# A change to a kernel

A Trainium2 kernel in Tile for eight cores. Each change is traced through the code before it is run; then its result is given, and at the end why.

## The reference

~~~python
import numpy as np
import jax
import jax.numpy as jnp
def _softmax(x, axis=-1):
    return jax.nn.softmax(x, axis=axis)
def _gelu(x):
    return jax.nn.gelu(x, approximate=True)
def _silu(x):
    return jax.nn.silu(x)
def _sigmoid(x):
    return jax.nn.sigmoid(x)
def _layernorm(x, axis=-1, eps=1e-05):
    m = jnp.mean(x, axis=axis, keepdims=True)
    v = jnp.var(x, axis=axis, keepdims=True)
    return (x - m) / jnp.sqrt(v + eps)
def _scatter_add(tgt, idx, src, axis=0):
    return tgt.at[idx].add(src)
def _segment_sum(src, seg, n):
    return jax.ops.segment_sum(src, seg, n)
kernel_name = 'mk_flamingo_gated_d1_seqx_r4_7b8cae'
def setup_float32(seed: int=0):
    np.random.seed(seed)
    _w = jnp.asarray
    def _rec_inputs():
        import jax
        import jax.numpy as jnp
        _rk = jax.random.key(0)
        x = 7.22e-05 + 1 * jax.random.normal(jax.random.fold_in(_rk, 1), (4, 512, 512), jnp.float32)
        _lenS = 512 - jax.random.randint(jax.random.fold_in(_rk, 7), (4,), 0, max(1, 512 // 4) + 1, jnp.int32)
        _lenS2 = 512 - jax.random.randint(jax.random.fold_in(_rk, 8), (4,), 0, max(1, 512 // 4) + 1, jnp.int32)
        _ctx_1024P = jax.random.normal(jax.random.fold_in(_rk, 11), (4, 16, 256), jnp.float32)
        _ctx_1024c = jax.random.dirichlet(jax.random.fold_in(_rk, 511), 0.3 * jnp.ones((16,), jnp.float32), (4, 512))
        _ctx_1024t = jnp.einsum('bsk,bkd->bsd', _ctx_1024c, _ctx_1024P)
        _ctx_1024t = _ctx_1024t * jax.lax.rsqrt(jnp.mean(jnp.square(_ctx_1024t)) + 1e-12) * 0.953939
        ctx_1024 = 2.81802e-05 + 1.00001 * (_ctx_1024t + 0.3 * jax.random.normal(jax.random.fold_in(_rk, 611), (4, 512, 256), jnp.float32))
        _g = jax.random.normal(jax.random.fold_in(_rk, 9001), (2, 1), jnp.float32)
        _g = jnp.sign(_g) * jnp.maximum(jnp.abs(_g), 1.0) + (_g == 0) * 1.0
        g_xattn = _g[0]
        g_ffn = _g[1]
        return (x, ctx_1024, g_xattn, g_ffn)
    x, ctx_1024, g_xattn, g_ffn = _rec_inputs()
    def _L0_xattn_setup():
        import jax, jax.numpy as jnp
        import numpy as np
        key = jax.random.key(0)
        ks = jax.random.split(key, 6)
        B, L, N, C, D = (8, 128, 512, 256, 128)
        return {'teacher_logits': jax.random.normal(ks[0], (B, L, N), dtype=jnp.float32), 'teacher_features': jax.random.normal(ks[1], (B, N, C), dtype=jnp.float32), 'Wq': jax.random.normal(ks[2], (D, C), dtype=jnp.float32) * (1.0 / np.sqrt(C)), 'bq': jnp.zeros((D,), dtype=jnp.float32), 'Wk': jax.random.normal(ks[3], (D, C), dtype=jnp.float32) * (1.0 / np.sqrt(C)), 'bk': jnp.zeros((D,), dtype=jnp.float32)}
    _L0_xattn_all = _L0_xattn_setup()
    _L0_xattn_in = {k: v for k, v in _L0_xattn_all.items() if k in ('Wq', 'bq', 'Wk', 'bk')}
    del _L0_xattn_all
    def _L0_ffn_setup():
        import jax, jax.numpy as jnp
        import numpy as np
        D_IN = 512
        D_OUT = 512
        EPS = 1e-05
        key = jax.random.key(0)
        k_x, k_w = jax.random.split(key)
        x = jax.random.normal(k_x, (8, 512, D_IN), dtype=jnp.float32)
        weight = jax.random.normal(k_w, (D_OUT, D_IN), dtype=jnp.float32)
        gamma = jnp.ones((D_OUT,), dtype=jnp.float32)
        beta = jnp.zeros((D_OUT,), dtype=jnp.float32)
        ln_weight = jnp.ones((D_IN,), dtype=jnp.float32)
        ln_bias = jnp.zeros((D_IN,), dtype=jnp.float32)
        return {'x': x, 'weight': weight, 'gamma': gamma, 'beta': beta, 'ln_weight': ln_weight, 'ln_bias': ln_bias}
    _L0_ffn_all = _L0_ffn_setup()
    _L0_ffn_in = {k: v for k, v in _L0_ffn_all.items() if k in ('weight', 'gamma', 'beta', 'ln_weight', 'ln_bias')}
    del _L0_ffn_all
    return {'x': x, 'ctx_1024': ctx_1024, 'g_xattn': g_xattn, 'g_ffn': g_ffn, 'L0_xattn_Wq': _L0_xattn_in['Wq'], 'L0_xattn_bq': _L0_xattn_in['bq'], 'L0_xattn_Wk': _L0_xattn_in['Wk'], 'L0_xattn_bk': _L0_xattn_in['bk'], 'L0_ffn_weight': _L0_ffn_in['weight'], 'L0_ffn_gamma': _L0_ffn_in['gamma'], 'L0_ffn_beta': _L0_ffn_in['beta'], 'L0_ffn_ln_weight': _L0_ffn_in['ln_weight'], 'L0_ffn_ln_bias': _L0_ffn_in['ln_bias']}
def reference_float32(x, ctx_1024, g_xattn, g_ffn, L0_xattn_Wq, L0_xattn_bq, L0_xattn_Wk, L0_xattn_bk, L0_ffn_weight, L0_ffn_gamma, L0_ffn_beta, L0_ffn_ln_weight, L0_ffn_ln_bias):
    import jax
    import jax.numpy as jnp
    def _L0_xattn_ref(teacher_logits, teacher_features, Wq, bq, Wk, bk):
        import jax, jax.numpy as jnp
        import numpy as np
        query = jnp.einsum('bnc,dc->bnd', teacher_features, Wq) + bq
        key = jnp.einsum('bnc,dc->bnd', teacher_features, Wk) + bk
        energy = jnp.einsum('bnd,bmd->bnm', query, key)
        attention = jax.nn.softmax(energy, axis=-1)
        x_m = jnp.einsum('bln,bmn->blm', teacher_logits, attention)
        return x_m
    def _L0_ffn_ref(x, weight, gamma, beta, ln_weight, ln_bias):
        import jax, jax.numpy as jnp
        import numpy as np
        D_IN = 512
        D_OUT = 512
        EPS = 1e-05
        mean = jnp.mean(x, axis=-1, keepdims=True)
        var = jnp.mean(jnp.square(x - mean), axis=-1, keepdims=True)
        xn = (x - mean) * jax.lax.rsqrt(var + EPS) * ln_weight + ln_bias
        quant_w = jnp.sign(weight)
        scale = jnp.max(jnp.abs(weight))
        out = jnp.einsum('bsk,ok->bso', xn, quant_w)
        return out * scale * gamma + beta
    x = x + jnp.tanh(g_xattn[0]) * _L0_xattn_ref(_layernorm(x, axis=-1), ctx_1024, L0_xattn_Wq, L0_xattn_bq, L0_xattn_Wk, L0_xattn_bk)
    x = x + jnp.tanh(g_ffn[0]) * _L0_ffn_ref(_layernorm(x, axis=-1), L0_ffn_weight, L0_ffn_gamma, L0_ffn_beta, L0_ffn_ln_weight, L0_ffn_ln_bias)
    return x
_drawn_inputs = setup_float32
def setup_float32(seed=0):
    import zlib
    import numpy as np
    out = dict(_drawn_inputs(seed))
    spreads = {'L0_xattn_bq': (0.0, 0.1),
     'L0_xattn_bk': (0.0, 0.1),
     'L0_ffn_gamma': (1.0, 0.2),
     'L0_ffn_beta': (0.0, 0.1),
     'L0_ffn_ln_weight': (1.0, 0.2),
     'L0_ffn_ln_bias': (0.0, 0.1)}
    factors = {}
    for name, (base, spread) in spreads.items():
        noise = np.random.default_rng([zlib.crc32(name.encode()), seed]).standard_normal(out[name].shape)
        drawn = base * np.exp(spread * noise) if base else spread * noise
        out[name] = jnp.asarray(drawn.astype(out[name].dtype))
    for name, factor in factors.items():
        out[name] = (out[name] * factor).astype(out[name].dtype)
    return out
def setup_inputs():
    return {k: jnp.asarray(v).astype(jnp.bfloat16) for k, v in setup_float32(0).items()}
def reference(**inputs):
    out = reference_float32(**{k: v.astype(jnp.float32) for k, v in inputs.items()})
    return jax.tree.map(lambda v: v.astype(jnp.bfloat16), out)
~~~

## The kernel

This version passes the check below. Lines that stand in the diff are not repeated here, as marked.

~~~python
# ... lines 1 to 91 stand in the diff
            nc.scalar.activation(
                out=p_sb[:, i, :], in_=pe[:], func=ACT.Exp, bias=nmax[:, i : i + 1], accum_out=ssum[:, i : i + 1]
            )
            nc.vector.reciprocal(rsum[:, i : i + 1], ssum[:, i : i + 1])
# ... lines 96 to 277 stand in the diff
~~~

## The check

Each version is built for the chip and then run in the instruction-level simulator with its race detector on. The run must end, and the outputs must be finite and agree with the reference within bounds. A version can fail by a data race, a semaphore race, a deadlock, NaN or inf, wrong values, a read of memory that it has not written, or a refusal by the build. The simulator fills memory that was never written with NaN and refuses most reads of bytes that still belong to an earlier tile. Tile gives a tile its slot at its first write; tiles of one tag take their slots in the order in which the code first writes them, while other ready work may be reordered; a deadlock over slots is found when the kernel is built.

## Change 1, to the kernel above

~~~diff
--- before.py
+++ after.py
@@ -1,91 +1,151 @@
+from contextlib import ExitStack
 import concourse.bass as bass
-import concourse.tile as tile
 from concourse import mybir
+from concourse.kernels.custom_comms.operand import get_peer_info
 from concourse.libnrt import PhysicalAddress
-from concourse.masks import make_identity
 from concourse.replica_groups import logical_to_physical_core_id
-from concourse.kernels.custom_comms.operand import get_peer_info
 F32 = mybir.dt.float32
 BF = mybir.dt.bfloat16
 ACT = mybir.ActivationFunctionType
 ALU = mybir.AluOpType
 AX = mybir.AxisListType
+ET = mybir.EngineType
 P = 128
+EPS = 1e-5
+SLAB = 520
 def input_shard_spec():
     return {
         "x": (("core_a", "core_b"), "hbm", None),
         "ctx_1024": (("core_a", "core_b"), None, None),
+        "L0_ffn_weight": (("core_b", "hbm"), None),
+        "L0_ffn_gamma": (("core_b", "hbm"),),
     }
+def bits(m):
+    return bin(m).count("1")
+def four(mask, k):
+    assert mask == 0xFFFF
+    return 0xF << (4 * k)
+class Arm:
+    def __init__(self, arm):
+        self.r = arm.logical % 8
+        self.h = self.r % 2
+        base = arm.logical - self.r
+        self.pas = [PhysicalAddress.from_phys(logical_to_physical_core_id(base + q)) for q in range(8)]
+        self.pa = arm.pa
+    def to(self, q):
+        return get_peer_info(self.pa, self.pas[q])
+    def mask(self, src, dst):
+        return get_peer_info(self.pas[src], self.pas[dst]).peer_dma_mask
 def kernel(tc, ins, outs):
     nc = tc.nc
-    x = ins["x"]
-    ctx = ins["ctx_1024"]
-    W = ins["L0_ffn_weight"]
+    x = ins["x"][0]
+    ctx = ins["ctx_1024"][0]
     out = outs[0]
-    from contextlib import ExitStack
     with ExitStack() as es:
         sb = es.enter_context(tc.sbuf_pool(name="sb", bufs=1))
         ps = es.enter_context(tc.psum_pool(name="ps", bufs=8))
-        def pst(dt=F32, shape=None):
+        def pst(shape=None, dt=F32):
             return ps.tile(shape or [P, 512], dt, name="pt", tag="pt")
-        ctx_sb = sb.tile([P, 4, 256], BF, name="ctx_sb")
-        wq_sb = sb.tile([P, 256], BF, name="wq_sb")
-        wk_sb = sb.tile([P, 256], BF, name="wk_sb")
-        x_sb = sb.tile([P, 2, 512], BF, name="x_sb")
-        w_sb = sb.tile([P, 4, 512], BF, name="w_sb")
-        bq_sb = sb.tile([P, 1], BF, name="bq_sb")
-        bk_sb = sb.tile([P, 1], BF, name="bk_sb")
-        gam = sb.tile([P, 4], BF, name="gam")
-        bet = sb.tile([P, 4], BF, name="bet")
-        lnw_bc = sb.tile([P, 512], BF, name="lnw_bc")
-        lnb_bc = sb.tile([P, 512], BF, name="lnb_bc")
-        g2 = sb.tile([P, 2], BF, name="g2")
-        nc.sync.dma_start(out=ctx_sb[:], in_=ctx[0].rearrange("(p j) c -> p j c", j=4))
-        nc.scalar.dma_start(out=wq_sb[:], in_=ins["L0_xattn_Wq"][:, :])
-        nc.scalar.dma_start(out=wk_sb[:], in_=ins["L0_xattn_Wk"][:, :])
-        nc.sync.dma_start(out=x_sb[:], in_=x[0].rearrange("(p j) c -> p j c", j=2))
-        nc.scalar.dma_start(out=bq_sb[:], in_=ins["L0_xattn_bq"][:].rearrange("(p o) -> p o", o=1))
-        nc.scalar.dma_start(out=bk_sb[:], in_=ins["L0_xattn_bk"][:].rearrange("(p o) -> p o", o=1))
+        def t(shape, dt, name):
+            return sb.tile(shape, dt, name=name)
+        ctx_sb = t([P, 4, 256], BF, "ctx_sb")
+        wq_sb = t([P, 256], BF, "wq_sb")
+        wk_sb = t([P, 256], BF, "wk_sb")
+        x_sb = t([P, 2, 512], BF, "x_sb")
+        w_sb = t([P, 512], BF, "w_sb")
+        bq_sb = t([P, 1], BF, "bq_sb")
+        bk_sb = t([P, 1], BF, "bk_sb")
+        gam = t([P, 1], BF, "gam")
+        lnr = t([8, P], BF, "lnr")
+        ber = t([1, 512], BF, "ber")
+        g2 = t([P, 2], BF, "g2")
+        nc.scalar.preload_act_table(ACT.Exp)
+        zero = t([P, 512], BF, "zero")
+        nc.vector.memset(zero[:], 0.0)
+        ident = t([P, P], BF, "ident")
+        nc.gpsimd.memset(ident[:], 0.0)
+        nc.gpsimd.affine_select(
+            out=ident[:], in_=ident[:], compare_op=ALU.not_equal, fill=1.0, base=0,
+            pattern=[[-1, P]], channel_multiplier=1,
+        )
+        nc.gpsimd.dma_start(out=wk_sb[:], in_=ins["L0_xattn_Wk"][:, :])
+        nc.gpsimd.dma_start(out=bk_sb[:], in_=ins["L0_xattn_bk"][:].rearrange("(p o) -> p o", o=1))
+        nc.gpsimd.dma_start(out=bq_sb[:], in_=ins["L0_xattn_bq"][:].rearrange("(p o) -> p o", o=1))
         nc.gpsimd.dma_start(out=g2[:, 0:1], in_=ins["g_xattn"][:].partition_broadcast(P))
         nc.gpsimd.dma_start(out=g2[:, 1:2], in_=ins["g_ffn"][:].partition_broadcast(P))
-        nc.sync.dma_start(out=w_sb[:], in_=W.rearrange("(p j) k -> p j k", j=4))
-        nc.gpsimd.dma_start(out=gam[:], in_=ins["L0_ffn_gamma"][:].rearrange("(p j) -> p j", j=4))
-        nc.gpsimd.dma_start(out=bet[:], in_=ins["L0_ffn_beta"][:].rearrange("(p j) -> p j", j=4))
-        nc.sync.dma_start(out=lnw_bc[:], in_=ins["L0_ffn_ln_weight"][:].partition_broadcast(P))
-        nc.sync.dma_start(out=lnb_bc[:], in_=ins["L0_ffn_ln_bias"][:].partition_broadcast(P))
-        ident = sb.tile([P, P], BF, name="ident")
-        make_identity(nc, ident[:])
-        ones_row = sb.tile([1, P], BF, name="ones_row")
-        nc.gpsimd.memset(ones_row[:], 1.0)
-        mhalf = sb.tile([P, 2], F32, name="mhalf")
-        nc.gpsimd.memset(mhalf[:], -0.5)
-        tg = sb.tile([P, 2], F32, name="tg")
-        nc.scalar.activation(out=tg[:], in_=g2[:], func=ACT.Tanh)
-        wT = sb.tile([P, 4, P], BF, name="wT")
-        pw = pst(BF, [P, 4, P])
-        for i, w in enumerate((wq_sb, wk_sb)):
+        nc.gpsimd.dma_start(out=gam[:], in_=ins["L0_ffn_gamma"][:].rearrange("(p o) -> p o", o=1))
+        for a in tc.SwitchCoreId([ET.SP], n=128):
+            h = Arm(a).h
+            hs = (h, 1 - h)
+            for s in range(2):
+                nc.sync.dma_start(
+                    out=ctx_sb[:, 2 * s : 2 * s + 2],
+                    in_=ctx[hs[s] * 256 : hs[s] * 256 + 256, :].rearrange("(j p) c -> p j c", p=P),
+                )
+            nc.sync.dma_start(out=wq_sb[:], in_=ins["L0_xattn_Wq"][:, :])
+            for s in range(2):
+                nc.sync.dma_start(
+                    out=x_sb[:, :, s * 256 : s * 256 + 256],
+                    in_=x[:, hs[s] * 256 : hs[s] * 256 + 256].rearrange("(i p) c -> p i c", p=P),
+                )
+            nc.sync.dma_start(out=w_sb[:], in_=ins["L0_ffn_weight"][:, :])
+            for k, nm in enumerate(("L0_ffn_ln_weight", "L0_ffn_ln_bias")):
+                for s in range(2):
+                    nc.sync.dma_start(
+                        out=lnr[4 * k + 2 * s : 4 * k + 2 * s + 2, :],
+                        in_=ins[nm][hs[s] * 256 : hs[s] * 256 + 256].rearrange("(c p) -> c p", p=P),
+                    )
+            for s in range(2):
+                nc.sync.dma_start(
+                    out=ber[:, s * 256 : s * 256 + 256],
+                    in_=ins["L0_ffn_beta"][hs[s] * 256 : hs[s] * 256 + 256].rearrange("(o c) -> o c", o=1),
+                )
+        ones_b = t([P, P], BF, "ones_b")
+        nc.vector.memset(ones_b[:], 1.0)
+        mhalf = t([P, 1], F32, "mhalf")
+        nc.vector.memset(mhalf[:], -0.5)
+        warm = pst()
+        for _ in range(5):
+            nc.tensor.matmul(warm[:], lhsT=zero[:, :P], rhs=zero[:], start=True, stop=True)
+        slab = t([P, SLAB], BF, "slab")
+        WT = t([P, 4, SLAB], BF, "WT")
+        aown = [t([P, 4, P], BF, f"aown{i}") for i in range(2)]
+        aoth = [t([P, 4, P], BF, f"aoth{i}") for i in range(2)]
+        mine = [t([P, 512], BF, f"mine{i}") for i in range(2)]
+        gath = [[t([P, 512], BF, f"gath{i}_{q}") for q in range(8)] for i in range(2)]
+        shared = [WT[:], aoth[0][:], aoth[1][:]] + [gath[i][q][:] for i in range(2) for q in range(1, 8)]
+        cc = es.enter_context(tc.collective(replica_groups=[list(range(8))], shared_outs=shared, sems=17))
+        sW, sA, sO = cc.sems[0], cc.sems[1:3], cc.sems[3:]
+        ctxT = t([P, 2, 4, P], BF, "ctxT")
+        for s in range(2):
+            pc = pst([P, 2, 2, P], BF)
             for c in range(2):
-                nc.tensor.transpose(pw[:, 2 * i + c, :], w[:, c * P : (c + 1) * P], ident[:])
-        nc.vector.tensor_copy(wT[:], pw[:])
-        ctxT = sb.tile([P, 2, 4, P], BF, name="ctxT")
+                for j in range(2):
+                    nc.tensor.transpose(pc[:, c, j, :], ctx_sb[:, 2 * s + j, c * P : (c + 1) * P], ident[:])
+            (nc.vector.tensor_copy if s == 0 else nc.scalar.copy)(ctxT[:, :, 2 * s : 2 * s + 2], pc[:])
+        wT = t([P, 4, P], BF, "wT")
+        for i, w in enumerate((wk_sb, wq_sb)):
+            pw = pst([P, 2, P], BF)
+            for c in range(2):
+                nc.tensor.transpose(pw[:, c, :], w[:, c * P : (c + 1) * P], ident[:])
+            (nc.vector.tensor_copy if i == 0 else nc.scalar.copy)(wT[:, 2 * i : 2 * i + 2], pw[:])
+        kT = t([P, 512], BF, "kT")
+        qT = t([P, 256], BF, "qT")
+        pk = pst()
         for c in range(2):
-            pc = pst(BF, [P, 4, P])
-            for j in range(4):
-                nc.tensor.transpose(pc[:, j, :], ctx_sb[:, j, c * P : (c + 1) * P], ident[:])
-            nc.vector.tensor_copy(ctxT[:, c], pc[:])
-        qT = sb.tile([P, 512], BF, name="qT")
-        kT = sb.tile([P, 512], BF, name="kT")
-        for i, (dst, b) in enumerate(((qT, bq_sb), (kT, bk_sb))):
-            pq = pst()
-            for c in range(2):
-                nc.tensor.matmul(pq[:], lhsT=wT[:, 2 * i + c, :], rhs=ctxT[:, c], start=c == 0, stop=c == 1)
-            nc.vector.tensor_scalar(out=dst[:], in0=pq[:], scalar1=b[:, 0:1], scalar2=None, op0=ALU.add)
-        p_sb = sb.tile([P, 4, 512], BF, name="p_sb")
-        nmax = sb.tile([P, 4], F32, name="nmax")
-        ssum = sb.tile([P, 4], F32, name="ssum")
-        rsum = sb.tile([P, 4], F32, name="rsum")
-        diag = sb.tile([P, 4, P], BF, name="diag")
-        for i in range(4):
+            nc.tensor.matmul(pk[:], lhsT=wT[:, c, :], rhs=ctxT[:, c], start=c == 0, stop=c == 1)
+        pq = pst([P, 256])
+        for c in range(2):
+            nc.tensor.matmul(pq[:], lhsT=wT[:, 2 + c, :], rhs=ctxT[:, c, 0:2], start=c == 0, stop=c == 1)
+        nc.vector.tensor_scalar(out=kT[:], in0=pk[:], scalar1=bk_sb[:, 0:1], scalar2=None, op0=ALU.add)
+        nc.scalar.activation(out=qT[:], in_=pq[:], func=ACT.Identity, bias=bq_sb[:, 0:1])
+        p_sb = t([P, 2, 512], BF, "p_sb")
+        nmax = t([P, 2], F32, "nmax")
+        ssum = t([P, 2], F32, "ssum")
+        rsum = t([P, 2], F32, "rsum")
+        diag = t([P, 2, P], BF, "diag")
+        tg = t([P, 2], F32, "tg")
+        for i in range(2):
             pe = pst()
             nc.tensor.matmul(pe[:], lhsT=qT[:, i * P : (i + 1) * P], rhs=kT[:], start=True, stop=True)
             nc.vector.tensor_reduce(out=nmax[:, i : i + 1], in_=pe[:], axis=AX.X, op=ALU.max, negate=True)
@@ -96,182 +156,225 @@
             nc.vector.tensor_scalar(
                 out=diag[:, i, :], in0=ident[:], scalar1=rsum[:, i : i + 1], scalar2=None, op0=ALU.mult
             )
-        xc = sb.tile([P, 2, 512], BF, name="xc")
-        xs = sb.tile([P, 2, 512], BF, name="xs")
-        xsT = sb.tile([P, 4, 2, P], BF, name="xsT")
-        st = sb.tile([P, 2, 6], F32, name="st")
-        mv = sb.tile([P, 2, 2], F32, name="mv")
-        rs = sb.tile([P, 2], F32, name="rs")
+            pa = pst([P, 4, P])
+            for c in range(4):
+                nc.tensor.matmul(
+                    pa[:, c, :], lhsT=p_sb[:, i, c * P : (c + 1) * P], rhs=diag[:, i], start=True, stop=True
+                )
+            (nc.scalar.copy if i == 0 else nc.vector.tensor_copy)(aown[i][:], pa[:])
+        att = aown + aoth
+        nc.scalar.activation(out=tg[:], in_=g2[:], func=ACT.Tanh)
+        xc = t([P, 2, 512], BF, "xc")
+        xs = t([P, 2, 512], BF, "xs")
+        xsT = [t([P, 4, P], BF, f"xsT{i}") for i in range(2)]
+        st = t([P, 2, 6], F32, "st")
+        mv = t([P, 2, 2], F32, "mv")
+        ve = t([P, 2], F32, "ve")
+        rs = t([P, 2], F32, "rs")
         for i in range(2):
             nc.vector.bn_stats(st[:, i], x_sb[:, i])
             nc.vector.bn_aggr(mv[:, i], st[:, i])
-        ve = sb.tile([P, 2], F32, name="ve")
-        nc.vector.tensor_scalar(out=ve[:], in0=mv[:, :, 1], scalar1=1e-5, scalar2=None, op0=ALU.add)
-        nc.gpsimd.tensor_tensor(out=rs[:], in0=ve[:], in1=mhalf[:], op=ALU.pow)
-        nc.vector.tensor_scalar(out=rs[:], in0=rs[:], scalar1=tg[:, 0:1], scalar2=None, op0=ALU.mult)
-        for i in range(2):
+            nc.vector.tensor_scalar(
+                out=ve[:, i : i + 1], in0=mv[:, i, 1:2], scalar1=EPS, scalar2=None, op0=ALU.add
+            )
+            nc.gpsimd.tensor_tensor(out=rs[:, i : i + 1], in0=ve[:, i : i + 1], in1=mhalf[:], op=ALU.pow)
+            nc.vector.tensor_scalar(
+                out=rs[:, i : i + 1], in0=rs[:, i : i + 1], scalar1=tg[:, 0:1], scalar2=None, op0=ALU.mult
+            )
             nc.vector.tensor_scalar(
                 out=xc[:, i], in0=x_sb[:, i], scalar1=mv[:, i, 0:1], scalar2=None, op0=ALU.subtract
             )
             nc.vector.tensor_scalar(
-                out=xs[:, i],
-                in0=x_sb[:, i],
-                scalar1=mv[:, i, 0:1],
-                scalar2=rs[:, i : i + 1],
-                op0=ALU.subtract,
-                op1=ALU.mult,
-            )
-        pxt = pst(BF, [P, 4, 2, P])
+                out=xs[:, i], in0=x_sb[:, i], scalar1=mv[:, i, 0:1], scalar2=rs[:, i : i + 1],
+                op0=ALU.subtract, op1=ALU.mult,
+            )
+            px = pst([P, 4, P], BF)
+            for c in range(4):
+                nc.tensor.transpose(px[:, c, :], xs[:, i, c * P : (c + 1) * P], ident[:])
+            nc.vector.tensor_copy(xsT[i][:], px[:])
+        sg = t([P, 512], BF, "sg")
+        gs = t([P, 1], F32, "gs")
+        gdiag = t([P, P], BF, "gdiag")
+        nc.scalar.activation(out=sg[:], in_=w_sb[:], func=ACT.Sign)
+        nc.gpsimd.tensor_tensor(out=gs[:], in0=gam[:], in1=tg[:, 1:2], op=ALU.mult)
+        nc.gpsimd.tensor_scalar(
+            out=gdiag[:], in0=ident[:], scalar1=gs[:, 0:1], scalar2=1.0, op0=ALU.mult, op1=ALU.mult
+        )
+        wmax = t([P, 1], F32, "wmax")
+        nc.vector.tensor_reduce(out=wmax[:], in_=w_sb[:], axis=AX.X, op=ALU.max, apply_absolute_value=True)
+        nc.vector.memset(slab[:, 512:SLAB], 0.0)
+        nc.vector.tensor_copy(slab[:, 512:513], wmax[:])
+        pf = pst([P, 4, P])
         for c in range(4):
-            for i in range(2):
-                nc.tensor.transpose(pxt[:, c, i, :], xs[:, i].rearrange("l (p j) -> l j p", j=4)[:, c, :], ident[:])
-        nc.vector.tensor_copy(xsT[:], pxt[:])
-        wmax = sb.tile([P, 1], F32, name="wmax")
-        nc.vector.tensor_reduce(
-            out=wmax[:], in_=w_sb[:].rearrange("p j k -> p (j k)"), axis=AX.X, op=ALU.max, apply_absolute_value=True
-        )
-        wmaxb = sb.tile([P, 1], BF, name="wmaxb")
-        nc.vector.tensor_copy(wmaxb[:], wmax[:])
-        pm = pst(BF, [1, P])
-        nc.tensor.transpose(pm[:], wmaxb[:], ident[:])
-        wm1 = sb.tile([1, 1], BF, name="wm1")
-        nc.vector.tensor_reduce(out=wm1[:], in_=pm[:], axis=AX.X, op=ALU.max)
-        pm2 = pst(F32, [P, 1])
-        nc.tensor.matmul(pm2[:], lhsT=ones_row[:], rhs=wm1[:], start=True, stop=True)
-        sc = sb.tile([P, 1], F32, name="sc")
-        nc.vector.tensor_scalar(out=sc[:], in0=pm2[:], scalar1=tg[:, 1:2], scalar2=None, op0=ALU.mult)
-        gs = sb.tile([P, 4], F32, name="gs")
-        nc.vector.tensor_scalar(out=gs[:], in0=gam[:], scalar1=sc[:, 0:1], scalar2=None, op0=ALU.mult)
-        sg = sb.tile([P, 4, 512], BF, name="sg")
-        nc.scalar.activation(out=sg[:], in_=w_sb[:], func=ACT.Sign)
-        sl = sb.tile([P, 4, 512], BF, name="sl")
-        scr = sb.tile([P, 4, 512], BF, name="scr")
-        cs = sb.tile([P, 4], F32, name="cs")
-        bl = sb.tile([P, 4], F32, name="bl")
-        gdiag = sb.tile([P, 4, P], BF, name="gdiag")
-        slc = sb.tile([P, 4, 512], BF, name="slc")
-        for j in range(4):
-            nc.vector.scalar_tensor_tensor(
-                out=sl[:, j], in0=sg[:, j], scalar=1.0, in1=lnw_bc[:], op0=ALU.mult, op1=ALU.mult,
-                accum_out=cs[:, j : j + 1],
-            )
-            nc.vector.scalar_tensor_tensor(
-                out=scr[:, j], in0=sg[:, j], scalar=1.0, in1=lnb_bc[:], op0=ALU.mult, op1=ALU.mult,
-                accum_out=bl[:, j : j + 1],
-            )
-        nc.vector.tensor_scalar(out=cs[:], in0=cs[:], scalar1=1.0 / 512, scalar2=None, op0=ALU.mult)
-        for j in range(4):
-            nc.vector.tensor_scalar(
-                out=slc[:, j], in0=sl[:, j], scalar1=cs[:, j : j + 1], scalar2=None, op0=ALU.subtract
-            )
-            nc.gpsimd.tensor_scalar(
-                out=gdiag[:, j], in0=ident[:], scalar1=gs[:, j : j + 1],
-                scalar2=float((1 + 1e-5) ** -0.5), op0=ALU.mult, op1=ALU.mult,
-            )
-        wfT = sb.tile([P, 4, 512], BF, name="wfT")
-        for c in range(4):
-            pf = pst()
-            pv = pf[:].rearrange("k (p j) -> k j p", j=4)
-            for j in range(4):
-                nc.tensor.matmul(
-                    pv[:, j, :], lhsT=slc[:, j, c * P : (c + 1) * P], rhs=gdiag[:, j], start=True, stop=True
-                )
-            nc.scalar.copy(wfT[:, c], pf[:])
-        bcol = sb.tile([P, 4], F32, name="bcol")
-        bt2 = sb.tile([P, 4], F32, name="bt2")
-        bhl = sb.tile([P, 4, 2], BF, name="bhl")
-        nc.vector.tensor_tensor(out=bcol[:], in0=bl[:], in1=gs[:], op=ALU.mult)
-        nc.vector.tensor_scalar(out=bt2[:], in0=bet[:], scalar1=tg[:, 1:2], scalar2=None, op0=ALU.mult)
-        nc.vector.tensor_tensor(out=bcol[:], in0=bcol[:], in1=bt2[:], op=ALU.add)
-        nc.vector.tensor_copy(bhl[:, :, 0], bcol[:])
-        nc.vector.tensor_tensor(out=bhl[:, :, 1], in0=bcol[:], in1=bhl[:, :, 0], op=ALU.subtract)
-        pb = pst(F32, [2, 512])
-        for j in range(4):
-            nc.tensor.matmul(
-                pb[:].rearrange("k (p j) -> k j p", j=4)[:, j, :], lhsT=bhl[:, j], rhs=ident[:], start=True, stop=True
-            )
-        brow = sb.tile([2, 512], BF, name="brow")
-        nc.vector.tensor_copy(brow[:], pb[:])
-        ones2 = sb.tile([2, P], BF, name="ones2")
-        nc.gpsimd.memset(ones2[:], 1.0)
-        pbb = pst()
-        nc.tensor.matmul(pbb[:], lhsT=ones2[:], rhs=brow[:], start=True, stop=True)
-        bias_bc = sb.tile([P, 512], F32, name="bias_bc")
-        nc.scalar.copy(bias_bc[:], pbb[:])
-        attT = sb.tile([P, 4, 512], BF, name="attT")
-        for c in range(4):
-            pa = pst()
-            pv = pa[:].rearrange("n (p i) -> n i p", i=4)
-            for i in range(4):
-                nc.tensor.matmul(
-                    pv[:, i, :], lhsT=p_sb[:, i, c * P : (c + 1) * P], rhs=diag[:, i], start=True, stop=True
-                )
-            if c % 2:
-                nc.vector.tensor_copy(attT[:, c], pa[:])
-            else:
-                nc.scalar.copy(attT[:, c], pa[:])
-        x1T = sb.tile([P, 4, 2, P], BF, name="x1T")
-        for h in range(2):
-            pt = pst(F32, [P, 2, 2, P])
-            for cc in range(2):
-                c = 2 * h + cc
+            nc.tensor.matmul(pf[:, c, :], lhsT=sg[:, c * P : (c + 1) * P], rhs=gdiag[:], start=True, stop=True)
+        nc.scalar.copy(slab[:, 0:512], pf[:].rearrange("k c o -> k (c o)"))
+        for a in tc.SwitchCoreId([ET.Pool], n=128):
+            m = Arm(a)
+            die = m.r // 4 * 4
+            j = m.r % 4
+            tr = []
+            for k in range(4):
+                q = die + k
+                i = m.to(q)
+                jj = (j + 2 * (q % 2)) % 4
+                dst = lambda ap: bass.Dst(ap, rid=i.peer_routing_id, pnc=i.peer_pid, write_sem=sW.sem)
+                if q % 2 == 0:
+                    pieces = [([slab[:]], [dst(WT[:, jj])])]
+                else:
+                    pieces = [
+                        ([slab[:, 0:256]], [dst(WT[:, jj, 256:512])]),
+                        ([slab[:, 256:512]], [dst(WT[:, jj, 0:256])]),
+                        ([slab[:, 512:SLAB]], [dst(WT[:, jj, 512:SLAB])]),
+                    ]
+                tr.append(bass.RemoteDMATransfer(dma_engine_mask=four(i.peer_dma_mask, k), pieces=pieces))
+            cc.remote_dma_fused(tr)
+        cc.wait_inc(sW, 16, acquire=[WT[:]])
+        for s in range(2):
+            for a in tc.SwitchCoreId([ET.Pool], n=128):
+                m = Arm(a)
+                i = m.to(m.r ^ 1)
+                cc.remote_dma(
+                    aoth[s][:], aown[s][:], remote_sem=sA[s], pid=i.peer_pid, routing_id=i.peer_routing_id,
+                    dma_engine_mask=i.peer_dma_mask,
+                )
+            cc.wait_inc(sA[s], 16, acquire=[aoth[s][:]])
+        pl = pst([P, 8], BF)
+        nc.tensor.transpose(pl[:], lnr[:], ident[0:8, 0:8])
+        lnc = t([P, 8], F32, "lnc")
+        nc.vector.tensor_copy(lnc[:], pl[:])
+        x1T = [t([P, 4, P], BF, f"x1T{i}") for i in range(2)]
+        x1b = [t([P, 512], F32, f"x1b{i}") for i in range(2)]
+        st2 = t([P, 2, 6], F32, "st2")
+        mv2 = t([P, 2, 2], F32, "mv2")
+        r2 = t([P, 2], F32, "r2")
+        dm = t([P, 2], F32, "dm")
+        mdiag = t([P, 2, P], BF, "mdiag")
+        bias_bc = t([P, 512], BF, "bias_bc")
+        csum_bc = t([P, 512], BF, "csum_bc")
+        is2 = t([P, 1], F32, "is2")
+        p1 = [None, None]
+        def x1_stage(i):
+            for g in range(2):
+                pt = pst([P, 2, P])
+                for cc_ in range(2):
+                    c = 2 * g + cc_
+                    for k in range(4):
+                        nc.tensor.matmul(pt[:, cc_], lhsT=att[c][:, k], rhs=xsT[i][:, k], start=k == 0, stop=False)
+                    nc.tensor.matmul(
+                        pt[:, cc_], lhsT=xc[:, i, c * P : (c + 1) * P], rhs=ident[:], start=False, stop=True
+                    )
+                nc.vector.tensor_scalar(
+                    out=x1T[i][:, 2 * g], in0=pt[:, 0], scalar1=lnc[:, 2 * g : 2 * g + 1], scalar2=None, op0=ALU.mult
+                )
+                nc.scalar.activation(
+                    out=x1T[i][:, 2 * g + 1], in_=pt[:, 1], func=ACT.Copy, scale=lnc[:, 2 * g + 1 : 2 * g + 2]
+                )
+            pp = pst()
+            p1[i] = pp
+            nc.tensor.matmul(pp[:], lhsT=ident[:], rhs=x_sb[:, i], start=True, stop=False)
+            for c in range(4):
                 for k in range(4):
                     nc.tensor.matmul(
-                        pt[:, cc], lhsT=attT[:, k, c * P : (c + 1) * P], rhs=xsT[:, k], start=k == 0, stop=False
+                        pp[:, c * P : (c + 1) * P], lhsT=xsT[i][:, k], rhs=att[c][:, k], start=False,
+                        stop=c == 3 and k == 3,
                     )
-                for i in range(2):
-                    nc.tensor.matmul(
-                        pt[:, cc, i], lhsT=xc[:, i, c * P : (c + 1) * P], rhs=ident[:], start=False, stop=i == 1
+            nc.vector.bn_stats(st2[:, i], pp[:])
+            nc.vector.bn_aggr(mv2[:, i], st2[:, i])
+            nc.vector.tensor_tensor(out=dm[:, i : i + 1], in0=mv[:, i, 0:1], in1=mv2[:, i, 0:1], op=ALU.subtract)
+            nc.vector.tensor_scalar(
+                out=mdiag[:, i], in0=ident[:], scalar1=dm[:, i : i + 1], scalar2=None, op0=ALU.mult
+            )
+        def const_stage():
+            wm = t([P, 1], BF, "wm")
+            nc.vector.tensor_reduce(out=wm[:], in_=WT[:, :, 512], axis=AX.X, op=ALU.max)
+            pm = pst([1, P], BF)
+            nc.tensor.transpose(pm[:], wm[:], ident[:])
+            wm1 = t([1, 1], BF, "wm1")
+            nc.vector.tensor_reduce(out=wm1[:], in_=pm[:], axis=AX.X, op=ALU.max)
+            pm2 = pst([P, 1])
+            nc.tensor.matmul(pm2[:], lhsT=ones_b[0:1, :], rhs=wm1[:], start=True, stop=True)
+            sc = t([P, 1], F32, "sc")
+            sc2 = t([P, 1], F32, "sc2")
+            nc.vector.tensor_copy(sc[:], pm2[:])
+            nc.vector.tensor_scalar(
+                out=sc2[:], in0=sc[:], scalar1=sc[:, 0:1], scalar2=1.0 / (1 + EPS), op0=ALU.mult, op1=ALU.mult
+            )
+            nc.vector.reciprocal(is2[:], sc2[:])
+            rep = t([P, 8, P], BF, "rep")
+            lns = t([P, 4], F32, "lns")
+            nc.vector.tensor_scalar(out=lns[:], in0=lnc[:, 4:8], scalar1=sc[:, 0:1], scalar2=None, op0=ALU.mult)
+            for c in range(4):
+                nc.gpsimd.tensor_scalar(
+                    out=rep[:, c], in0=ones_b[:], scalar1=lnc[:, c : c + 1], scalar2=1.0, op0=ALU.mult, op1=ALU.mult
+                )
+                nc.gpsimd.tensor_scalar(
+                    out=rep[:, 4 + c], in0=ones_b[:], scalar1=lns[:, c : c + 1], scalar2=1.0,
+                    op0=ALU.mult, op1=ALU.mult,
+                )
+            bet = t([1, 512], BF, "bet")
+            nc.gpsimd.tensor_scalar(
+                out=bet[:], in0=ber[:], scalar1=tg[0:1, 1:2], scalar2=1.0, op0=ALU.mult, op1=ALU.mult
+            )
+            pcs = pst([P, 4, P])
+            for c in range(4):
+                nc.tensor.matmul(pcs[:], lhsT=rep[:, c], rhs=wchunk(c), start=c == 0, stop=c == 3)
+            nc.scalar.copy(csum_bc[:], pcs[:].rearrange("l j o -> l (j o)"))
+            pb = pst([P, 4, P])
+            for c in range(4):
+                nc.tensor.matmul(pb[:], lhsT=rep[:, 4 + c], rhs=wchunk(c), start=c == 0, stop=False)
+            nc.tensor.matmul(
+                pb[:].rearrange("l j o -> l (j o)"), lhsT=ones_b[0:1, :], rhs=bet[:], start=False, stop=True
+            )
+            nc.scalar.copy(bias_bc[:], pb[:].rearrange("l j o -> l (j o)"))
+        def r2_stage(i):
+            nc.vector.tensor_scalar(
+                out=r2[:, i : i + 1], in0=mv2[:, i, 1:2], scalar1=EPS * EPS / (1 + EPS), scalar2=is2[:, 0:1],
+                op0=ALU.add, op1=ALU.mult,
+            )
+            nc.gpsimd.tensor_tensor(out=r2[:, i : i + 1], in0=r2[:, i : i + 1], in1=mhalf[:], op=ALU.pow)
+        def wchunk(c):
+            return WT[:, :, c * P : (c + 1) * P]
+        def ffn_stage(i):
+            pp = p1[i]
+            nc.tensor.matmul(pp[:], lhsT=ident[:], rhs=bias_bc[:], start=False, stop=True, skip_group_check=True)
+            nc.scalar.copy(x1b[i][:], pp[:])
+            pff = pst([P, 4, P])
+            for c in range(4):
+                nc.tensor.matmul(pff[:], lhsT=x1T[i][:, c], rhs=wchunk(c), start=c == 0, stop=False)
+            pf2 = pff[:].rearrange("l j o -> l (j o)")
+            nc.tensor.matmul(pf2, lhsT=mdiag[:, i], rhs=csum_bc[:], start=False, stop=True)
+            nc.vector.scalar_tensor_tensor(
+                out=mine[i][:], in0=pf2, scalar=r2[:, i : i + 1], in1=x1b[i][:], op0=ALU.mult, op1=ALU.add
+            )
+        def send_stage(i):
+            for a in tc.SwitchCoreId([ET.Pool, ET.SP], n=128):
+                m = Arm(a)
+                if m.r:
+                    n = m.to(0)
+                    dst = lambda ap: bass.Dst(
+                        ap, rid=n.peer_routing_id, pnc=n.peer_pid, write_sem=sO[7 * i + m.r - 1].sem
                     )
-            if h:
-                nc.vector.tensor_copy(x1T[:, 2 * h : 2 * h + 2], pt[:])
-            else:
-                nc.scalar.copy(x1T[:, 2 * h : 2 * h + 2], pt[:])
-        x1b = sb.tile([P, 2, 512], F32, name="x1b")
-        st2 = sb.tile([P, 2, 6], F32, name="st2")
-        mv2 = sb.tile([P, 2, 2], F32, name="mv2")
-        r2 = sb.tile([P, 2], F32, name="r2")
-        mine = sb.tile([P, 2, 512], BF, name="mine")
-        for i in range(2):
-            p1 = pst()
-            for k in range(4):
-                nc.tensor.matmul(p1[:], lhsT=xsT[:, k, i], rhs=attT[:, k], start=k == 0, stop=False)
-            nc.tensor.matmul(p1[:], lhsT=ident[:], rhs=x_sb[:, i], start=False, stop=True)
-            nc.vector.bn_stats(st2[:, i], p1[:])
-            nc.vector.bn_aggr(mv2[:, i], st2[:, i])
-            nc.vector.tensor_scalar(
-                out=r2[:, i : i + 1], in0=mv2[:, i, 1:2], scalar1=1e-10 / (1 + 1e-5), scalar2=None, op0=ALU.add
-            )
-            nc.gpsimd.tensor_tensor(out=r2[:, i : i + 1], in0=r2[:, i : i + 1], in1=mhalf[:, 0:1], op=ALU.pow)
-            nc.vector.tensor_tensor(out=x1b[:, i], in0=p1[:], in1=bias_bc[:], op=ALU.add)
-        gath = sb.tile([P, 8, 2, 512], BF, name="gath")
-        with tc.collective(replica_groups=[list(range(8))], shared_outs=[gath[:]], sems=1) as cc:
-            for i in range(2):
-                pff = pst()
-                for c in range(4):
-                    nc.tensor.matmul(pff[:], lhsT=x1T[:, c, i], rhs=wfT[:, c], start=c == 0, stop=c == 3)
-                nc.vector.scalar_tensor_tensor(
-                    out=mine[:, i], in0=pff[:], scalar=r2[:, i : i + 1], in1=x1b[:, i], op0=ALU.mult, op1=ALU.add
-                )
-            for arm in tc.SwitchCoreId([mybir.EngineType.Pool, mybir.EngineType.SP], n=128):
-                r = arm.logical % 8
-                base = arm.logical - r
-                pas = [PhysicalAddress.from_phys(logical_to_physical_core_id(base + q)) for q in range(8)]
-                if r != 0:
-                    info = get_peer_info(arm.pa, pas[0])
-                    cc.remote_dma(
-                        gath[:, r],
-                        mine[:],
-                        remote_sem=cc.sems[0],
-                        pid=info.peer_pid,
-                        routing_id=info.peer_routing_id,
-                        dma_engine_mask=info.peer_dma_mask,
-                    )
+                    g = gath[i][m.r]
+                    if m.h == 0:
+                        pieces = [([mine[i][:]], [dst(g[:])])]
+                    else:
+                        pieces = [
+                            ([mine[i][:, 0:256]], [dst(g[:, 256:512])]),
+                            ([mine[i][:, 256:512]], [dst(g[:, 0:256])]),
+                        ]
+                    cc.remote_dma_fused([bass.RemoteDMATransfer(dma_engine_mask=n.peer_dma_mask, pieces=pieces)])
                 else:
-                    tot = sum(bin(get_peer_info(pas[q], pas[0]).peer_dma_mask).count("1") for q in range(1, 8))
-                    cc.wait_entry_barrier(synchronizes=[gath[:]])
-                    cc.wait_inc(cc.sems[0], tot, acquire=[gath[:]])
-                    ov = out.rearrange("b (h p i) m -> (b h) p i m", h=2, i=2)
-                    nc.sync.dma_start(out=ov[0], in_=mine[:])
+                    ov = out.rearrange("b (h i p) m -> (b h) i p m", h=2, i=2)
+                    nc.sync.dma_start(out=ov[0, i], in_=mine[i][:])
                     for q in range(1, 8):
-                        nc.sync.dma_start(out=ov[q], in_=gath[:, q])
+                        cc.wait_inc(sO[7 * i + q - 1], bits(m.mask(q, 0)), acquire=[gath[i][q][:]])
+                        nc.sync.dma_start(out=ov[q, i], in_=gath[i][q][:])
+        x1_stage(0)
+        const_stage()
+        r2_stage(0)
+        ffn_stage(0)
+        x1_stage(1)
+        r2_stage(1)
+        send_stage(0)
+        ffn_stage(1)
+        send_stage(1)
~~~

### Trace

1. Hunks in order.
- Spec: `L0_ffn_weight` and `L0_ffn_gamma` are split over `("core_b", "hbm")`, four shards of 128 rows.
- `Arm`, `four`, `bits`: peer lookups and DMA masks; `h = r % 2`.
- Loads: `ctx_sb`, `x_sb`, `lnr`, `ber` are filled in the order `hs = (h, 1 - h)`; `w_sb` is now [128,512].
- `warm`: five matmuls on `zero`. Collective: 17 semaphores, `WT`, `aoth`, `gath` shared.
- Attention: two row tiles per core instead of four; results in `aown[i]`, exchanged into `aoth[s]`.
- Weight slabs: built per core, sent to the four cores of a die into `WT`, waited on `sW`.
- `x1_stage`, `const_stage`, `r2_stage`, `ffn_stage`, `send_stage`: rebuilt arithmetic, gather with 14 semaphores.

2. Shards. `x` is split over (core_a, core_b) for batch and hbm for rows, so r = 4a + 2b + h. A core has `x` of [256,512] and the whole `ctx` of [512,256]. Cores r and r^1 share a batch and differ in h. The weight shard is j = r % 4, matching `j = m.r % 4`.

3. Column orders of local buffers. Let global chunks be 0..3 of 128. Core 0 has `hs = (0, 1)`, so its local chunks 0,1,2,3 are global 0,1,2,3. Core 1 has `hs = (1, 0)`, so its local chunks are global 2,3,0,1. This holds for `ctx_sb` rows, for `x_sb` columns, for `lnr` and for `ber`.

4. Is the weight exchange consistent with those orders? The slab is `sg[:, c*P...]` transposed, c being a global k chunk, since `w_sb` is loaded unpermuted. To an odd q it goes as `slab[:, 0:256]` to `WT[:, jj, 256:512]` and `slab[:, 256:512]` to `WT[:, jj, 0:256]`, which gives k order 2,3,0,1. The output block is `jj = (j + 2) % 4`, so shard 2 lands in block 0. Both axes match the odd receiver's order. The maximum at column 512 goes to column 512 either way. Closed by those three `pieces`.

5. Increments on `sW`. Each receiver has four senders, and `four(mask, k)` gives four engines each, 4 × 4 = 16, equal to `wait_inc(sW, 16, ...)`, provided a transfer increments once per engine and not once per piece. The Trainium skill does not say how a fused transfer counts. Nothing printed contradicts the count.

6. Attention order. `kT` comes from all of `ctxT[:, c]`, so its columns are keys in the local order; `qT` comes from `ctxT[:, c, 0:2]`, the core's own 256 rows. `p_sb[:, i, :]` therefore has own query rows and locally ordered key columns. `pa[:, c, :]` uses `lhsT=p_sb[:, i, c * P : (c + 1) * P]` and `rhs=diag[:, i]`, giving key chunk c (local) on partitions and query rows on columns. So `aown[i][:, k]` holds key chunk k in the computing core's order.

7. The reference forms `einsum('bln,bmn->blm')`: the softmax axis n is contracted with columns of the normalised `x`. The code uses `lhsT=att[c][:, k], rhs=xsT[i][:, k]`, where c is the output chunk and k the contracted chunk. For c = 0, 1 on core 0, `att[c] = aown[c]`: k = 0 is key chunk 0, and `xsT[i][:, 0]` is x chunk 0. On core 1, c = 0, k = 0 is global 2 on both sides. Own chunks agree.

8. Do c = 2, 3 agree as well? `att = aown + aoth`, so c = 2 reads `aoth[0]`, which the partner filled by `cc.remote_dma(aoth[s][:], aown[s][:], ...)`, the whole tile in its own layout. On core 0, `aoth[0]` is core 1's `aown[0]`. Output chunk: core 1's first query tile is global 2, correct for c = 2. Contracted chunk k = 0: core 1's local key chunk 0 is global 2. It is multiplied by core 0's `xsT[i][:, 0]`, x columns global 0. For k = 1 it is global 3 against 1; k = 2 gives 0 against 2; k = 3 gives 1 against 3. All four pairs are mismatched.

9. Could a later line restore the order? The operand in the second use is again `lhsT=xsT[i][:, k], rhs=att[c][:, k]`, the same k. No copy between `wait_inc(sA[s], 16, ...)` and `x1_stage` rearranges `aoth`, and no index adds 2 for c >= 2. On core 1 the situation is mirrored. The attention is not symmetric between halves, so half of the columns of the added term are contracted against wrong `x` columns.

10. Size. The attention term is scaled by `tanh(g_xattn)` with |g| at least 1, so at least 0.76, and normalised `x` is of order one. Energies sum 128 products of features of order one, so the softmax is fairly peaked and the term is not averaged away. The error on 256 of 512 columns is of order several tenths or more, and it also enters the FFN through `x1T` and the statistics. All of it stays finite.

11. PSUM accumulation. `pp` starts with `start=True` over 512 columns, later matmuls add, and `ffn_stage` adds `bias_bc` with `start=False`. `bn_stats` only reads, and the Trainium skill's PSUM page says that VectorE leaves the written bits alone, so the late add accumulates. In `pt`, the second group's `start=True` clears bits of the first after it is complete, harmless. Slots: `pp` of i = 0 is released after `x1b[0]` is copied, and the short-lived tiles between need fewer than eight banks.

12. FFN arithmetic. `dm` is the mean of x minus the mean of x1, added through `mdiag` times `csum_bc`; x1T holds x1 less the mean of x. `r2` becomes sc / sqrt(v(1+EPS) + EPS²), which is both layernorms folded with the scale. `lns` carries the scale for the bias. These agree with the reference.

13. Gather. For odd r the two halves are swapped back into `g`; semaphore `7 * i + r - 1` runs over 0..13, and `cc.sems[3:]` has 14. Each `mine[i]` and `gath[i][q]` is a separate tile. No explicit `wait_entry_barrier` is printed; whether the collective supplies one on the first remote DMA cannot be read from these lines.

14. Weighing. Builder questions on fused increments and the entry barrier stay open, with no line showing a fault. The mismatch of step 8 is certain on every schedule. The forecast is that the kernel runs to the end and returns finite outputs that are wrong, because `aoth` keeps the partner's key-chunk order while `xsT` has the receiver's.

Verdict before the run: it gives wrong values (chance of passing: 7 in 100).

### Result

The version gave wrong values.

~~~text
AssertionError: relative error 4.800133e-01 > 2e-2
assert 0.48001331602797287 < 0.02
~~~

## Trying a fix

Step 8 found it: the relative error of 4.800133e-01 against the bound 2e-2 comes from `att[c][:, k]` for c = 2 and 3. There `aoth` carries the partner's chunk order, two chunks off from `xsT[i][:, k]`. Both matmuls in `x1_stage` need the partner tile's index rotated by 2; every core needs the same rotation.

~~~diff
--- before.py
+++ after.py
@@ -260,5 +260,7 @@
                     c = 2 * g + cc_
                     for k in range(4):
-                        nc.tensor.matmul(pt[:, cc_], lhsT=att[c][:, k], rhs=xsT[i][:, k], start=k == 0, stop=False)
+                        nc.tensor.matmul(
+                            pt[:, cc_], lhsT=att[c][:, (k + c // 2 * 2) % 4], rhs=xsT[i][:, k], start=k == 0, stop=False
+                        )
                     nc.tensor.matmul(
                         pt[:, cc_], lhsT=xc[:, i, c * P : (c + 1) * P], rhs=ident[:], start=False, stop=True
@@ -276,5 +278,5 @@
                 for k in range(4):
                     nc.tensor.matmul(
-                        pp[:, c * P : (c + 1) * P], lhsT=xsT[i][:, k], rhs=att[c][:, k], start=False,
+                        pp[:, c * P : (c + 1) * P], lhsT=xsT[i][:, k], rhs=att[c][:, (k + c // 2 * 2) % 4], start=False,
                         stop=c == 3 and k == 3,
                     )
~~~

For c = 0 and 1 the index stays k. For c = 2 and 3 it becomes 2, 3, 0, 1, which names the same global chunk as `xsT[i][:, k]` on even and odd cores alike. Tiles, transfers, counts and slots are unchanged. The FFN folding, weight order and output swap agree with the reference when recounted. What remains is a fault that the wrong values hid, such as bf16 rounding of `bias_bc`; it looks unlikely. Chance of passing: 90 in 100.

The patched version passed the check.

The run confirms that the chunk index was the fault behind the wrong values and that no second fault stops this check; the patched version was not run on a chip. The patch cures the fault, adds no order and gives up nothing of the change. The sender could instead swap chunk pairs of `aown[s]` in pieces, as the slab pieces do for odd receivers. The run did not test the two hunks separately.

## Why change 1 failed

The deciding rule is arithmetic in the code: both operands of a contraction must name the same chunk. Before the change each core computed all four row tiles itself, in one order, so no attention tile crossed between cores. Rotating the index undoes the partner's order on either core parity and changes no wait. A chip executing the failing operands would compute the same wrong sums; that is not run.

The trace in hindsight. The forecast was right. Steps 8 and 9 decided it, and both hold when recounted.

Step 5 assumed how a fused transfer counts, and step 13 left the entry barrier open. The patched version touches neither and passed, so the simulator accepts both; the chip was not run. Step 10 estimated the size of the error without computing it. Step 12 leaves out a factor: `x1T` holds x1 less the mean of x, multiplied by the layernorm weight in `lnc`. Its conclusion stands, because `csum_bc` carries the same weight through `rep`.

To carry over. When a change lets each core keep data in its own rotated order, check for every tile sent to a peer that both its output and its contracted index name the receiver's chunks at the point of use. The order may be changed when the tile is sent, as the weight pieces do, or by the index when it is read, as the patch does. The attention tiles had the right output index but the wrong contracted one.
